# A change to a kernel

A Trainium2 kernel in raw Bass. Each change is traced through the code before it is run; then its result is given, and at the end why.

## The inputs

From the reference program:

~~~python
kernel_name = 'mk_perceiver_d1_seqx_r4_23d271'
~~~

The reference program's inputs, by name, type and shape:

~~~text
x: float32 [1, 128, 256]
ctx_1024: float32 [1, 12544, 256]
L0_xattn_Wq: float32 [256, 512]
L0_xattn_bq: float32 [512]
L0_xattn_Wk: float32 [256, 512]
L0_xattn_bk: float32 [512]
L0_xattn_Wv: float32 [256, 256]
L0_xattn_bv: float32 [256]
L0_xattn_Wo: float32 [256, 256]
L0_xattn_bo: float32 [256]
L0_xattn_pos_bias: float32 [1, 16, 1, 1]
L0_attn_W_in: float32 [256, 1024]
L0_attn_conv_w: float32 [512, 1, 4]
L0_attn_W_x: float32 [512, 32]
L0_attn_W_dt: float32 [16, 512]
L0_attn_b_dt: float32 [512]
L0_attn_W_Bp: float32 [16, 512]
L0_attn_D_param: float32 [512]
L0_attn_W_out: float32 [512, 256]
L0_ffn_k0: bool [512, 1024]
L0_ffn_k1: bool [1024, 1024]
L0_ffn_k2: bool [1024, 256]
L0_ffn_s0: float32 []
L0_ffn_s1: float32 []
L0_ffn_s2: float32 []
~~~

## The kernel

This version passes the check below. Parts that the changes do not touch are left out, as marked.

~~~python
import math
from contextlib import ExitStack
import concourse.bass as bass
from concourse import mybir
FP32 = mybir.dt.float32
BF16 = mybir.dt.bfloat16
U8 = mybir.dt.uint8
I32 = mybir.dt.int32
ACT = mybir.ActivationFunctionType
ALU = mybir.AluOpType
AX = mybir.AxisListType
P = 128
D = 256
DK = D // P
H = 16
R = 32
DH = D // H
VW = DH + 1
TOPK = 32
S_LEN = 12544
TC = 7
TW = TC * P
HW = TW // 2
NT = S_LEN // TW
SUB = HW // 2
NSUB = TW // SUB
G = H * R // P
# ... lines 28 to 34 stand in the diff
TAPS = 4
F1 = 1024
# ... lines 37 to 42 stand in the diff
        def sb(name, shape, dt=FP32):
            return ctx.enter_context(nc.sbuf_tensor(name, shape, dt))
        def pb(name, shape):
            return ctx.enter_context(nc.psum_tensor(name, shape, FP32))
        def sem(name):
            return ctx.enter_context(nc.semaphore(name))
# ... lines 49 to 64 stand in the diff
        xn = sb("xn", [P, D])
        xnT = sb("xnT", [P, DK, P])
        att = sb("att", [P, D])
        wo = sb("wo", [P, DK, D])
        bo_bc = sb("bo_bc", [P, D])
        ident = sb("ident", [P, P])
# ... lines 71 to 75 left out
        pos = sb("pos", [P, H])
        nbias = sb("nbias", [P, 2])
        thr = sb("thr", [P, 2])
        rowmax = sb("rowmax", [P, 2])
# ... lines 80 to 86 stand in the diff
        wbp = sb("wbp", [DS, DI])
# ... lines 88 to 126 stand in the diff
        x1nT = room(D).rearrange("p (k n) -> p k n", k=DK)
# ... lines 128 to 147 stand in the diff
        w1b = wb[:, o1:o2].rearrange("p (k n) -> p k n", k=K1R)
        w2b = wb[:, o2:o2 + K2R * D].rearrange("p (k n) -> p k n", k=K2R)
        psA = [pb(f"psA{i}", [P, 2, 512]) for i in range(2)]
        psT = pb("psT", [P, 2, 512])
# ... lines 152 to 157 stand in the diff
        s_id = sem("identity_ready")
        s_one = sem("ones_ready")
        s_ln = sem("ln_chain")
        s_sq = sem("ln_sqrt")
# ... lines 162 to 167 left out
        s_qw = sem("q_rows_written")
# ... lines 169 to 173 left out
        s_r = sem("key_rest_ready")
        s_k2 = sem("key_part2_ready")
        s_k3 = sem("key_part3_ready")
        s_kw = [sem(f"key_rows_written{g}") for g in range(G)]
        s_vm = sem("values_projected")
        s_v = sem("values_ready")
        s_kin = [sem(f"key_tile_in{i}") for i in range(KRING)]
        s_mm = sem("scores_in_psum")
        s_cp = sem("scores_in_sbuf")
        s_exp = sem("exp_ready")
# ... lines 184 to 193 stand in the diff
        s_fl = sem("flag_ready")
# ... lines 195 to 208 stand in the diff
            "z_taken", "output")}
        s_out = sem("output_written")
        block = ctx.enter_context(nc.Block())
# ... lines 212 to 214 left out
        def scalar_tail(act):
            def wait(n):
                act.wait_ge(T[n], 1)
            def f(dst, src, func, done, **kw):
                nc.scalar.activation(dst, src, func, **kw).then_inc(T[done], 1)
            wait("att_turned")
            f(flat(attT), psM[:, 0:D], ACT.Copy, "attT_ready")
            wait("var1")
            f(rstd[:, 0:1], mv[:, 1:2], ACT.Sqrt, "std1")
            wait("x1n_turned")
# ... lines 225 to 238 left out
            f(flat(x2nT), psM[:, 0:D], ACT.Copy, "x2nT_ready")
        def tensor_tail(pe):
            def turn_rows(src, ready, done):
                pe.wait_ge(*ready)
# ... lines 243 to 249 stand in the diff
            last.then_inc(T["wo_done"], 1)
            turn_rows(x1n, (T["x1n_ready"], 1), "x1n_turned")
            pe.wait_ge(T["x1nT_ready"], 1)
            pe.wait_ge(s_w3, 32)
            for j, done in enumerate(("xc_done", "z_done")):
                for c in range(CI):
                    for k in range(DK):
                        col = j * DI + c * P
                        last = nc.tensor.matmul(psA[j][:, 0, c * P:(c + 1) * P], w_in[:, k, col:col + P], x1nT[:, k, :],
                                                start=(k == 0), stop=(k == DK - 1))
                last.then_inc(T[done], 1)
            pe.wait_ge(T["u_ready"], 1)
            for j in range(2):
                for c in range(CI):
                    last = nc.tensor.matmul(psM[0:DS, j * P:(j + 1) * P], wx[:, c, j * DS:(j + 1) * DS], u[:, c, :],
                                            start=(c == 0), stop=(c == CI - 1))
            last.then_inc(T["low_rank_done"], 1)
            pe.wait_ge(T["xp_ready"], 1)
            for j, (w, done) in enumerate(((wdt, "dt_done"), (wbp, "bp_done"))):
                for c in range(CI):
                    last = nc.tensor.matmul(psT[:, j, c * P:(c + 1) * P], w[:, c * P:(c + 1) * P], xp[0:DS, j, :],
# ... lines 271 to 273 left out
            for c in range(CI):
                last = nc.tensor.matmul(psO[:, 0:D], y[:, c, :], w_out[:, c, :], start=(c == 0), stop=(c == CI - 1))
# ... lines 276 to 292 left out
            for k in range(K2R):
                for i in range(3):
                    last = nc.tensor.matmul(psO[:, 0:D], hp[2][i][:, k * P:(k + 1) * P], w2b[:, k, :],
                                            start=(k == 0 and i == 0), stop=(k == K2R - 1 and i == 2))
            last.then_inc(T["ffn2_done"], 1)
        def vector_tail(dve):
            cnt = [0]
            def link(ins):
                cnt[0] += 1
                ins.then_inc(s_dv, 1)
                dve.wait_ge(s_dv, cnt[0])
# ... lines 304 to 309 left out
            def norm(src, dst, var, std, ready):
                link(V.bn_stats(stats[:, :], src))
                link(V.bn_aggr(mv[:, :], stats[:, :]))
                V.tensor_scalar(mv[:, 1:2], mv[:, 1:2], EPS, None, ALU.add).then_inc(T[var], 1)
                dve.wait_ge(T[std], 1)
# ... lines 315 to 320 stand in the diff
            norm(x1, x1n, "var1", "std1", "x1n_ready")
            dve.wait_ge(T["xc_done"], 1)
            link(V.tensor_copy(xpad[:, :, TAPS:], psA[0][:, 0, :].rearrange("p (c n) -> p c n", c=CI)))
            src = None
            for j in range(TAPS):
                dst = conv if j % 2 else conv2
# ... lines 327 to 387 left out
        def _(sp):
# ... lines 389 to 397 left out
            sp.dma_start(wv, a["L0_xattn_Wv"].rearrange("(k p) n -> p k n", p=P)).then_inc(s_wload, 16)
            sp.wait_ge(s_qp, 2)
            places = {(0, 0): 0, (1, 0): 0, (2, 0): 0, (3, 0): 1, (0, 1): 2, (1, 1): 1, (2, 1): 1, (3, 1): 3}
            for (s, b), i in places.items():
                src = (qpart + [qzero])[i].rearrange("p (g q) -> p g q", g=G)
                sp.dma_start(qry_parts[:, :, s, b, :], src).then_inc(s_qw, 16)
            sp.wait_ge(s_qw, 16 * len(places))
            sp.dma_start(qstack[:, :, :, :], qry_rows.rearrange("(h p) b q -> p h b q", p=P)).then_inc(s_qs, 16)
            def key_writes(t, last=False):
                for g in range(G):
# ... lines 408 to 410 left out
                    sp.wait_ge(s_k1, u + 1)
                    sp.dma_start(key_parts[rows, 0, cols], part1[g]).then_inc(s_kw[g], 16)
                    sp.dma_start(key_parts[rows, 3, cols], part1[g]).then_inc(s_kw[g], 16)
                    sp.wait_ge(s_k2, u + 1)
# ... lines 415 to 429 stand in the diff
            for t in range(KRING):
                stream(0, t)
            for t in range(KRING, NT):
                sp.wait_ge(s_mm, t - KRING + 1)
                stream(0, t)
            with sp.Fori(1, H) as h:
                for t in range(NT):
                    sp.wait_ge(s_mm, h * NT + (t - KRING + 1))
                    stream(h, t)
# ... lines 439 to 445 stand in the diff
            sp.wait_ge(T["output"], 1)
            sp.dma_start(out[0], fin).then_inc(s_out, 16)
            sp.wait_ge(s_out, 16)
        @block.gpsimd
        def _(pool):
            nc.gpsimd.memset(ident[:, :], 0.0).then_inc(s_id, 1)
            nc.gpsimd.memset(ones[:, :], 1.0).then_inc(s_one, 1)
# ... lines 453 to 477 stand in the diff
        @block.scalar
        def _(act):
            def bcast(dst, src, n):
                act.dma_start(dst, src.rearrange("(o n) -> o n", o=1).broadcast_to([P, n])).then_inc(s_ld, 16)
            def cols(dst, src):
                act.dma_start(dst, src.rearrange("(g p) -> p g", p=P), allow_slow_non_contiguous=True).then_inc(s_ld, 16)
# ... lines 484 to 495 left out
            for i in range(3):
                act.dma_start(sc[:, i:i + 1], a[f"L0_ffn_s{i}"].rearrange("(o n) -> o n", o=1)
                              .broadcast_to([P, 1])).then_inc(s_ld, 16)
# ... lines 499 to 501 left out
            nc.scalar.activation(xnT[:, :, :], psM[:, 0:D].rearrange("p (k n) -> p k n", k=DK),
                                 ACT.Copy).then_inc(s_xc, 1)
            act.wait_ge(s_ld, 16 * (SMALL + 1))
            def take_ctxT(t, i, k):
                act.wait_ge(s_tp, 2 * t + k + 1)
                if k == 0:
                    act.wait_ge(s_vm, TC * t)
                nc.scalar.activation(ctxT[i][:, k, :], psTf[:, 0:TW], ACT.Copy).then_inc(s_ct, 1)
            def take_part1(t, g):
                u = G * t + g
                act.wait_ge(s_kp, u + 1)
                if not (isinstance(t, int) and t == 0):
# ... lines 514 to 519 stand in the diff
                take_part1(t, 0)
                if more:
# ... lines 522 to 527 stand in the diff
                key_tile(t, t, True)
            with act.Fori(1, NT // 2 - 1) as i:
                for j in range(2):
# ... lines 531 to 583 stand in the diff
            for k in range(DK):
                last = nc.tensor.transpose(psM[:, k * P:(k + 1) * P], xn[:, k * P:(k + 1) * P], ident[:, :])
            last.then_inc(s_xt, 1)
            pe.wait_ge(s_xc, 1)
            pe.wait_ge(s_wload, 48)
            for g in range(G):
                for k in range(DK):
                    last = nc.tensor.matmul(psO[:, g * P:(g + 1) * P], wq[:, k, g * P:(g + 1) * P], xnT[:, k, :],
                                            start=(k == 0), stop=(k == DK - 1))
            last.then_inc(s_qm, 1)
            def turn_ctx(t, i, k):
                if k == 0:
                    n = (t // 2 + 1) if isinstance(t, int) else None
                    pe.wait_ge(s_ctx[i], 16 * n if n is not None else 8 * (t - i) + 16)
                pe.wait_ge(s_ct, 2 * t + k)
                for c in range(TC):
                    last = nc.tensor.transpose(psTf[:, c * P:(c + 1) * P], ctx_sb[i][:, c, k * P:(k + 1) * P],
                                               ident[:, :])
                last.then_inc(s_tp, 1)
            def project_keys(t, i, g):
# ... lines 604 to 606 left out
                for a_ in range(2):
                    for k in range(DK):
                        last = nc.tensor.matmul(psA[g % 2][:, a_, 0:HW], wk[:, k, g * P:(g + 1) * P],
# ... lines 610 to 612 left out
            def project_values(t, i):
                for c in range(TC):
# ... lines 615 to 620 left out
                    for k in range(DK):
                        last = nc.tensor.matmul(bank[:, 0:D], ctxT[i][:, k, c * P:(c + 1) * P], wv[:, k, :],
                                                start=(k == 0), stop=(k == DK - 1))
                    last.then_inc(s_vm, 1)
            def key_tile(t, i, more):
                if more:
                    turn_ctx(t + 1, 1 - i, 0)
                project_keys(t, i, 0)
                if more:
                    turn_ctx(t + 1, 1 - i, 1)
                for g in range(1, G):
                    project_keys(t, i, g)
                project_values(t, i)
# ... lines 634 to 643 left out
            def score_tile(hA, t):
                n = hA * NT + t
                pe.wait_ge(s_kin[t % KRING], 16 * (2 * hA + t // KRING + 1))
                if not (isinstance(hA, int) and n < 2):
                    pe.wait_ge(s_cp, n - 1)
                for a_ in range(2):
                    cols = kring[:, (t % KRING) * TW + a_ * HW:(t % KRING) * TW + (a_ + 1) * HW]
                    for b in range(2):
                        lhsT = qstack[:, hA, b, :] if isinstance(hA, int) else qstack[:, bass.ds(hA, 1), b, :]\
# ... lines 653 to 717 stand in the diff
            dve.wait_ge(s_sq, 1)
            link(nc.vector.reciprocal(rstd[:, 1:2], rstd[:, 0:1]))
            nc.vector.tensor_scalar(xn[:, :], x0[:, :], mv[:, 0:1], rstd[:, 1:2], ALU.subtract,
                                    ALU.mult).then_inc(s_xn, 1)
            dve.wait_ge(s_qm, 1)
            for g in range(G):
                q = nc.vector.tensor_scalar(qf[:, g * P:(g + 1) * P], psO[:, g * P:(g + 1) * P], bq[:, g:g + 1],
                                            1.0 / math.sqrt(R), ALU.add, ALU.mult)
                link(q)
            link(nc.vector.tensor_copy(qpart[0], qf))
            link(nc.vector.tensor_tensor(out=qrest, in0=qf, in1=qpart[0], op=ALU.subtract))
# ... lines 729 to 736 stand in the diff
                    if not (isinstance(t, int) and u < 2):
                        dve.wait_ge(s_k3, u - 1)
                    nc.vector.scalar_tensor_tensor(
                        out=rest[g % 2].rearrange("p (a n) -> p a n", a=2), in0=psA[g % 2][:, :, 0:HW],
                        scalar=bk[:, g:g + 1], in1=part1[g].rearrange("p (a n) -> p a n", a=2),
                        op0=ALU.add, op1=ALU.subtract).then_inc(s_r, 1)
# ... lines 743 to 811 stand in the diff
                    ins.then_inc(s_gen, 1)
                    dve.wait_ge(s_gen, cnt[0])
                def fold(src):
                    chain(nc.vector.tensor_copy(merge[:, TOPK:TOPK + SUB], src))
                    for r in range(TOPK // 8):
                        chain(nc.vector.max(top[:, 8 * r:8 * r + 8], merge[:, :]))
                        chain(nc.vector.match_replace(merge[:, :], top[:, 8 * r:8 * r + 8], merge[:, :], NEG))
                    chain(nc.vector.tensor_copy(merge[:, 0:TOPK], top[:, :]))
                    dve.sem_clear(s_gen)
                    cnt[0] = 0
                chain(nc.vector.memset(merge[:, 0:TOPK], NEG))
# ... lines 823 to 853 stand in the diff
    import concourse.bacc as _bacc
    from concourse import mybir as _mybir
    from concourse.bass_utils import run_bass_kernel_spmd as _run
# ... lines 857 to 868 left out
~~~

## The check

Each version is built for the chip and then run in the instruction-level simulator with its race detector on. The run must end, and the outputs must be finite and agree with the reference within bounds. A version can fail by a data race, a semaphore race, a deadlock, NaN or inf, wrong values, a read of memory that it has not written, or a refusal by the build. The simulator fills memory that was never written with NaN and refuses most reads of bytes that still belong to an earlier tile. The race detector takes semaphore waits and drains, with what follows from them, as order. Queue order serves between TensorE's matmuls and transposes, except in the row-tile case below; on another engine it does not order a compute instruction's write after an earlier compute instruction's read, whatever the distance. It also counts as data races, when nothing orders them, two engines on one PSUM bank and 32-partition quadrant, reads included; two matmuls from different row tiles of one tiling mode into one bank and quadrant; and two Pool instructions in which different Q7 cores both read or both write the same 16 partitions, the cores being counted from each operand's start partition. A wait on an engine's compute instruction covers its earlier compute instructions. Most reads of SBUF or PSUM bytes last written under another tensor's name are refused, padding included.

## Change 1, to the kernel above

~~~diff
--- before.py
+++ after.py
@@ -28,7 +28,10 @@
 NSPLIT = 4
 KRING = 7
 C0 = 4
-C1 = TC - C0
+QUAD = 32
+NQ = P // QUAD
+HELPED = (1, 4, 7, 10, 13)
+NHELP = len(HELPED)
 DI = 512
 DS = 16
 CI = DI // P
@@ -37,6 +40,7 @@
 NEG = -3.0e38
 EPS = 1e-5
 LINKS = 11
+FLAG_T = 9
 def perceiver_block(nc, a, out):
     ctx = ExitStack()
     with ctx:
@@ -49,16 +53,17 @@
         key_rows = nc.dram_tensor("key_rows", (H * R * NSPLIT, S_LEN), BF16, kind="Internal").ap()
         key_parts = key_rows.rearrange("(n s) c -> n s c", s=NSPLIT)
         qry_rows = nc.dram_tensor("qry_rows", (H * R * NSPLIT, 2, P), BF16, kind="Internal").ap()
+        value_rows = nc.dram_tensor("value_rows", (H, P, S_LEN // P * VW), FP32, kind="Internal").ap()
         qry_parts = qry_rows.rearrange("(g p s) b q -> p g s b q", g=G, s=NSPLIT)
-        values = sb("values", [P, S_LEN // P, H * VW])
-        values4 = values[:, :, :].rearrange("p c (h w) -> p c h w", w=VW)
-        scores = sb("scores", [P, NT * TW])
+        scores2 = sb("scores", [P, 2, NT * TW])
+        vhead = sb("vhead", [P, 2, S_LEN // P, VW])
+        outT = sb("outT", [P, H + 1, P])
+        select = sb("select", [P, VW])
         kring = sb("kring", [P, KRING * TW], BF16)
         probs = sb("probs", [P, 2, TW])
-        pt0 = sb("pt0", [P, C0 * P])
-        pt1 = sb("pt1", [P, C1 * P])
+        pt = sb("pt", [P, 2, TW])
         qstack = sb("qstack", [P, H, 2, P], BF16)
-        cand = sb("cand", [P, NT * NSUB * 8])
+        cand = sb("cand", [P, 2, NT * NSUB * 8])
         merge = sb("merge", [P, TOPK + SUB])
         top = sb("top", [P, TOPK])
         x0 = sb("x0", [P, D])
@@ -80,7 +85,7 @@
         flag = sb("flag", [P, 2])
         flag_i = sb("flag_i", [1, 1], I32)
         ones = sb("ones", [P, 1])
-        rsum = sb("rsum", [P, 1])
+        rsum = sb("rsum", [P, H])
         cw = sb("cw", [P, CI, TAPS])
         wx = sb("wx", [P, CI, 2 * DS])
         wdt = sb("wdt", [DS, DI])
@@ -88,39 +93,34 @@
         bdt = sb("bdt", [P, CI])
         dpar = sb("dpar", [P, CI])
         sc = sb("sc", [P, 3])
-        def view(base, at, n):
-            return base[:, at:at + n]
-        ctx_sb = [view(scores, i * TC * D, TC * D).rearrange("p (c d) -> p c d", c=TC) for i in range(2)]
-        at = 2 * TC * D
-        ctxT = [view(scores, at + i * DK * TW, DK * TW).rearrange("p (k n) -> p k n", k=DK) for i in range(2)]
-        at += 2 * DK * TW
-        rest = [view(scores, at + i * TW, TW) for i in range(2)]
-        at += 2 * TW
+        sflat = scores2[:, :, :].rearrange("p a n -> p (a n)")
+        at = [0]
+        def view(base, lo, n):
+            return base[:, lo:lo + n]
+        def place(n):
+            v = view(sflat, at[0], n)
+            at[0] += n
+            return v
         half = TW // 2
-        part1 = [view(scores, at + g * half, half).bitcast(BF16) for g in range(G)]
-        at += G * half
-        pflat = probs[:, :, :].rearrange("p a n -> p (a n)")
-        wk = view(pflat, 0, DK * G * P).rearrange("p (k n) -> p k n", k=DK)
-        wv = view(pflat, DK * G * P, DK * D).rearrange("p (k n) -> p k n", k=DK)
-        part2 = [view(kring[:, :], g * TW, TW) for g in range(G)]
-        part3 = [pt0[:, 0:half].bitcast(BF16), view(kring[:, :], 4 * TW, TW), view(kring[:, :], 5 * TW, TW),
-                 view(kring[:, :], 6 * TW, TW)]
-        bv_bc = view(scores, at, D)
-        at += D
-        wq = view(scores, at, DK * G * P).rearrange("p (k n) -> p k n", k=DK)
-        at += DK * G * P
-        assert at <= NT * TW, at
-        vflat = values[:, :, :].rearrange("p c n -> p (c n)")
-        qf = view(vflat, 0, G * P)
-        qrest = view(vflat, G * P, G * P)
-        qpart = [view(vflat, (2 + i) * G * P, G * P // 2).bitcast(BF16) for i in range(3)]
-        qzero = view(vflat, 5 * G * P, G * P // 2).bitcast(BF16)
+        ctx_sb = [place(TC * D).rearrange("p (c d) -> p c d", c=TC) for _ in range(2)]
+        ctxT = [place(DK * TW).rearrange("p (k n) -> p k n", k=DK) for _ in range(2)]
+        rest = [place(TW) for _ in range(2)]
+        part1, part2, part3 = [[place(half).bitcast(BF16) for _ in range(G)] for _ in range(3)]
+        vtile = [place(H * TC * VW).rearrange("p (h c w) -> p h c w", h=H, c=TC) for _ in range(2)]
+        wk = place(DK * G * P).rearrange("p (k n) -> p k n", k=DK)
+        wv = place(DK * D).rearrange("p (k n) -> p k n", k=DK)
+        wq = place(DK * G * P).rearrange("p (k n) -> p k n", k=DK)
+        bv_bc = place(D)
+        qf, qrest = place(G * P), place(G * P)
+        qpart = [place(G * P // 2).bitcast(BF16) for _ in range(3)]
+        qzero = place(G * P // 2).bitcast(BF16)
+        assert at[0] <= 2 * NT * TW, at
         kflat = kring[:, :].bitcast(FP32)
         w_in = view(kflat, 0, DK * 2 * DI).rearrange("p (k n) -> p k n", k=DK)
         w_out = view(kflat, DK * 2 * DI, CI * D).rearrange("p (k n) -> p k n", k=CI)
         vt = [0]
         def room(n):
-            v = view(vflat, vt[0], n)
+            v = view(sflat, NT * TW + vt[0], n)
             vt[0] += n
             return v
         x1, x1n, x2, x2n, fin = room(D), room(D), room(D), room(D), room(D)
@@ -128,20 +128,23 @@
         x2nT = room(D).rearrange("p (k n) -> p k n", k=DK)
         attT = room(D).rearrange("p (k n) -> p k n", k=DK)
         xpad = room(CI * (P + TAPS)).rearrange("p (c n) -> p c n", c=CI)
+        mark = vt[0]
         c4 = lambda: room(CI * P).rearrange("p (c n) -> p c n", c=CI)
         z_sb, conv, conv2, u, e1, e2, dt, sp, absd, keep, hs, y, bp, ub, sz = [c4() for _ in range(15)]
         xp = room(2 * P).rearrange("p (b n) -> p b n", b=2)
         FT = F1 // P
+        assert vt[0] <= NT * TW
+        vt[0] = mark
         f32h = [room(FT * P) for _ in range(2)]
         frest = room(FT * P)
         hp = [[room(FT * P // 2).bitcast(BF16) for _ in range(3)] for _ in range(3)]
-        assert vt[0] <= (S_LEN // P) * H * VW
+        assert vt[0] <= NT * TW
         K0R, K1R, K2R = 2 * D // P, F1 // P, F1 // P
         w8n = (K0R * F1 + K1R * F1 + K2R * D) // 4
-        w8 = view(scores, 0, w8n).bitcast(U8)
+        w8 = view(sflat, 0, w8n).bitcast(U8)
         wbn = (K0R * F1 + K1R * F1 + K2R * D) // 2
         W8T = -(-w8n // TW)
-        wb = view(scores, W8T * TW, wbn).bitcast(BF16)
+        wb = view(sflat, W8T * TW, wbn).bitcast(BF16)
         assert W8T * TW + wbn <= NT * TW
         o1, o2 = K0R * F1, (K0R + K1R) * F1
         w0b = wb[:, 0:o1].rearrange("p (k n) -> p k n", k=K0R)
@@ -152,6 +155,7 @@
         psTf = psT[:, :, :].rearrange("p a n -> p (a n)")
         psO = pb("psO", [P, 512])
         psM = pb("psM", [P, 512])
+        psH = (psO, psM)
         s_ld = sem("small_loads")
         s_ctx = [sem(f"ctx_in{i}") for i in range(2)]
         s_wload = sem("weights_in")
@@ -184,10 +188,12 @@
         s_msk = sem("masked_ready")
         s_t0 = sem("probsT_bank0")
         s_t1 = sem("probsT_bank1")
-        s_e0 = sem("pt0_ready")
-        s_e1 = sem("pt1_ready")
-        s_pv0 = sem("pv_part0")
-        s_pv1 = sem("pv_part1")
+        s_e0 = sem("pt_from_scalar")
+        s_e1 = sem("pt_from_vector")
+        s_pv = sem("weighted_sum_added")
+        s_vw = [sem(f"values_written{i}") for i in range(2)]
+        s_vin = [sem(f"values_in{i}") for i in range(2)]
+        s_sel = sem("select_ready")
         s_max = sem("candidates_ready")
         s_lk = sem("threshold_chain")
         s_thr = sem("threshold_ready")
@@ -195,14 +201,13 @@
         s_fs = sem("flag_summed")
         s_fi = sem("flag_int_ready")
         s_gen = sem("general_path_chain")
-        s_rc = sem("rowsum_inverse")
         s_oev = sem("head_output_taken")
         s_w3 = sem("state_weights_in")
         s_w8 = sem("ffn_bytes_in")
         s_wb = sem("ffn_weights_ready")
         s_dv = sem("tail_vector_chain")
         T = {n: sem(n) for n in (
-            "att_turned", "attT_ready", "wo_done", "var1", "std1", "x1n_ready", "x1n_turned", "x1nT_ready",
+            "sums_done", "att_ready", "att_turned", "attT_ready", "wo_done", "var1", "std1", "x1n_ready", "x1n_turned", "x1nT_ready",
             "xc_done", "z_done", "conv_ready", "u_exp", "z_exp", "u_ready", "low_rank_done", "xp_ready", "dt_done",
             "bp_done", "abs_ready", "dt_exp", "dt_exp1", "dt_ln", "y_ready", "mix_done", "var2", "std2", "x2n_ready",
             "x2n_turned", "x2nT_ready", "in_parts", "ffn0_done", "h0_parts", "ffn1_done", "h1_parts", "ffn2_done",
@@ -243,7 +248,12 @@
                 for k in range(DK):
                     last = nc.tensor.transpose(psM[:, k * P:(k + 1) * P], src[:, k * P:(k + 1) * P], ident[:, :])
                 last.then_inc(T[done], 1)
-            turn_rows(att, (s_oev, H + 1), "att_turned")
+            pe.wait_ge(s_oev, H + 2)
+            for h in range(H):
+                last = nc.tensor.matmul(psA[0][:, 0, h * VW:(h + 1) * VW], outT[:, h + 1, :], select[:, :],
+                                        start=True, stop=True)
+            last.then_inc(T["sums_done"], 1)
+            turn_rows(att, (T["att_ready"], 1), "att_turned")
             pe.wait_ge(T["attT_ready"], 1)
             for k in range(DK):
                 last = nc.tensor.matmul(psO[:, 0:D], attT[:, k, :], wo[:, k, :], start=(k == 0), stop=(k == DK - 1))
@@ -315,6 +325,12 @@
                 link(V.reciprocal(rstd[:, 1:2], rstd[:, 0:1]))
                 V.tensor_scalar(dst, src, mv[:, 0:1], rstd[:, 1:2], ALU.subtract, ALU.mult).then_inc(T[ready], 1)
             link(V.memset(flat(xpad), 0.0))
+            dve.wait_ge(T["sums_done"], 1)
+            sums = psA[0][:, 0, 0:H * VW].rearrange("p (h w) -> p h w", w=VW)
+            link(V.reciprocal(rsum[:, :], sums[:, :, DH:VW].rearrange("p h w -> p (h w)")))
+            V.tensor_tensor(out=att[:, :].rearrange("p (h d) -> p h d", h=H), in0=sums[:, :, 0:DH],
+                            in1=rsum[:, :].rearrange("p (h w) -> p h w", w=1).broadcast_to([P, H, DH]),
+                            op=ALU.mult).then_inc(T["att_ready"], 1)
             dve.wait_ge(T["wo_done"], 1)
             link(V.tensor_tensor(out=x1, in0=psO[:, 0:D], in1=bo_bc[:, :], op=ALU.add))
             link(V.tensor_tensor(out=x1, in0=x1, in1=x0[:, :], op=ALU.add))
@@ -415,15 +431,24 @@
                     sp.dma_start(key_parts[rows, 1, cols], part2[g]).then_inc(s_kw[g], 16)
                     sp.wait_ge(s_k3, u + 1)
                     sp.dma_start(key_parts[rows, 2, cols], part3[g]).then_inc(s_kw[g], 16)
+            def value_writes(t, i):
+                sp.wait_ge(s_v, TC * (t + 1))
+                sp.dma_start(value_rows[:, :, bass.ds(t * TC * VW, TC * VW)].rearrange("h p n -> p h n"),
+                             vtile[i].rearrange("p h c w -> p h (c w)")).then_inc(s_vw[i], 16)
             with sp.Fori(0, NT // 2 - 1) as i:
                 for j in range(2):
                     key_writes(2 * i + j)
+                    value_writes(2 * i + j, j)
                     sp.wait_ge(s_tp, 2 * (2 * i + j + 1))
                     load_ctx(2 * i + j + 2, j)
             for t in range(NT - 2, NT):
                 key_writes(t)
+                value_writes(t, t % 2)
             for g in range(G):
                 sp.wait_ge(s_kw[g], 4 * 16 * NT)
+            for i in range(2):
+                sp.wait_ge(s_vw[i], 16 * NT // 2)
+                sp.dma_start(vhead[:, i, :, :].rearrange("p c w -> p (c w)"), value_rows[i]).then_inc(s_vin[i], 16)
             def stream(h, t):
                 sp.dma_start(kring[:, (t % KRING) * TW:(t % KRING + 1) * TW],
                              key_rows[bass.ds(h * P, P), t * TW:(t + 1) * TW]).then_inc(s_kin[t % KRING], 16)
@@ -439,7 +464,7 @@
             sp.wait_ge(s_mm, H * NT)
             sp.dma_start(w_in, a["L0_attn_W_in"].rearrange("(k p) n -> p k n", p=P)).then_inc(s_w3, 16)
             sp.dma_start(w_out, a["L0_attn_W_out"].rearrange("(k p) n -> p k n", p=P)).then_inc(s_w3, 16)
-            sp.wait_ge(s_msk, (H - 1) * NT + W8T)
+            sp.wait_ge(s_msk, (H - 2) * NT + W8T)
             for k, lo, rows, n in (("L0_ffn_k0", 0, K0R, F1), ("L0_ffn_k1", o1, K1R, F1), ("L0_ffn_k2", o2, K2R, D)):
                 sp.dma_start(w8[:, lo:lo + rows * n].rearrange("p (k n) -> p k n", k=rows),
                              a[k].rearrange("(k p) n -> p k n", p=P)).then_inc(s_w8, 16)
@@ -453,25 +478,27 @@
             pool.wait_ge(s_id, 1)
             nc.gpsimd.affine_select(out=ident[:, :], in_=ident[:, :], compare_op=ALU.not_equal, fill=1.0, base=0,
                                     pattern=[[-1, P]], channel_multiplier=1).then_inc(s_id, 1)
-            pool.wait_ge(s_qw, 16 * 8)
-            nc.gpsimd.memset(values4[:, :, :, DH:VW], 1.0).then_inc(s_one, 1)
-            def split(t, g):
-                u = G * t + g
-                pool.wait_ge(s_r, u + 3)
-                if not isinstance(t, int):
+            for i in range(2):
+                nc.gpsimd.memset(vtile[i][:, :, :, DH:VW], 1.0).then_inc(s_one, 1)
+            def third_part(t, g):
+                pool.wait_ge(s_k2, G * t + g + 1)
+                if not (isinstance(t, int) and t == 0):
                     pool.wait_ge(s_kw[g], 64 * t)
-                    pool.nop(nofuse=True)
-                nc.gpsimd.tensor_copy(part2[g], rest[g % 2]).then_inc(s_k2, 1)
-                pool.wait_ge(s_k2, u + 1)
                 nc.gpsimd.tensor_tensor(out=part3[g], in0=rest[g % 2], in1=part2[g],
                                         op=ALU.subtract).then_inc(s_k3, 1)
             for g in range(G):
-                split(0, g)
+                third_part(0, g)
             with pool.Fori(1, NT) as t:
                 for g in range(G):
-                    split(t, g)
+                    third_part(t, g)
+            with pool.Fori(0, (H - 2) // 2) as i:
+                for j in range(2):
+                    pool.wait_ge(s_pv, (2 * i + j + 1) * NT + 2)
+                    pool.dma_start(vhead[:, j, :, :].rearrange("p c w -> p (c w)"),
+                                   value_rows[bass.ds(2 * i + j + 2, 1)].rearrange("o p n -> (o p) n"))\
+                        .then_inc(s_vin[j], 16)
             pool.wait_ge(s_w8, 48)
-            pool.wait_ge(s_msk, H * NT)
+            pool.wait_ge(s_msk, (H - 1) * NT)
             for lo, n in ((0, o1), (o1, o2 - o1), (o2, K2R * D)):
                 nc.gpsimd.tensor_scalar(wb[:, lo:lo + n], w8[:, lo:lo + n], 2.0, -1.0, ALU.mult,
                                         ALU.add).then_inc(s_wb, 1)
@@ -514,6 +541,9 @@
                     act.wait_ge(s_kw[g], 64 * t)
                 nc.scalar.activation(part1[g].rearrange("p (a n) -> p a n", a=2), psA[g % 2][:, :, 0:HW],
                                      ACT.Identity, bias=bk[:, g:g + 1]).then_inc(s_k1, 1)
+            def take_part2(t, g):
+                act.wait_ge(s_r, G * t + g + 3)
+                nc.scalar.activation(part2[g], rest[g % 2], ACT.Copy).then_inc(s_k2, 1)
             def key_tile(t, i, more):
                 if more:
                     take_ctxT(t + 1, 1 - i, 0)
@@ -522,6 +552,8 @@
                     take_ctxT(t + 1, 1 - i, 1)
                 for g in range(1, G):
                     take_part1(t, g)
+                    take_part2(t, g - 1)
+                take_part2(t, G - 1)
             take_ctxT(0, 0, 0)
             take_ctxT(0, 0, 1)
             for t in range(2):
@@ -531,53 +563,60 @@
                     key_tile(2 * i + j, j, True)
             key_tile(NT - 2, 0, True)
             key_tile(NT - 1, 1, False)
-            def copy_scores(hA, t):
+            def copy_scores(hA, par, t):
                 n = hA * NT + t
                 act.wait_ge(s_mm, n + 1)
-                if not (isinstance(hA, int) and hA == 0):
-                    act.wait_ge(s_msk, n - NT + 1)
+                if not (isinstance(hA, int) and hA < 2):
+                    act.wait_ge(s_msk, n - 2 * NT + 1)
                 elif t == 0:
                     act.wait_ge(s_vm, TC * (NT + 1))
                     act.wait_ge(s_v, TC * NT)
                     for g in range(G):
                         act.wait_ge(s_kw[g], 64 * NT)
-                nc.scalar.activation(scores[:, t * TW:(t + 1) * TW].rearrange("p (a n) -> p a n", a=2),
+                    for i in range(2):
+                        act.wait_ge(s_vw[i], 8 * NT)
+                nc.scalar.activation(scores2[:, par, t * TW:(t + 1) * TW].rearrange("p (a n) -> p a n", a=2),
                                      psA[t % 2][:, :, 0:HW], ACT.Copy).then_inc(s_cp, 1)
-            def exps(hB, t):
+            def exps(hB, par, t):
                 m = hB * NT + t
                 if t == 0:
                     act.wait_ge(s_thr, hB + 1)
                 act.wait_ge(s_t1, m + 1)
-                nc.scalar.activation(probs[:, t % 2, :], scores[:, t * TW:(t + 1) * TW], ACT.Exp,
-                                     bias=nbias[:, 0:1]).then_inc(s_exp, 1)
-            def take_pt0(hB, t):
+                nc.scalar.activation(probs[:, t % 2, :], scores2[:, par, t * TW:(t + 1) * TW], ACT.Exp,
+                                     bias=nbias[:, par:par + 1]).then_inc(s_exp, 1)
+            def take_pt(hB, t):
                 m = hB * NT + t
-                act.wait_ge(s_t0, m + 1)
-                act.wait_ge(s_pv0, m + 1)
-                nc.scalar.activation(pt0[:, :], psT[:, 0, 0:C0 * P], ACT.Copy).then_inc(s_e0, 1)
-            def head(hB, hA):
+                act.wait_ge(s_pv, m + 1)
+                if t in HELPED:
+                    act.wait_ge(s_t0, m + 1)
+                    nc.scalar.activation(pt[:, t % 2, 0:C0 * P], psT[:, 0, 0:C0 * P], ACT.Copy).then_inc(s_e0, 1)
+                else:
+                    act.wait_ge(s_t1, m + 3)
+                    nc.scalar.activation(pt[:, t % 2, :], psTf[:, 0:TW], ACT.Copy).then_inc(s_e0, 1)
+            def head(hB, hA, par):
                 if hB is not None:
-                    exps(hB, 0)
+                    exps(hB, par, 0)
                 for t in range(NT):
                     if hB is not None and t + 1 < NT:
-                        exps(hB, t + 1)
+                        exps(hB, par, t + 1)
                     if hA is not None:
-                        copy_scores(hA, t)
+                        copy_scores(hA, par, t)
                     if hB is not None:
-                        take_pt0(hB, t)
-            head(None, 0)
-            with act.Fori(0, H - 1) as h:
-                head(h, h + 1)
-            head(H - 1, None)
+                        take_pt(hB, t)
+            for par in range(2):
+                head(None, par, par)
+            with act.Fori(0, H // 2 - 1) as i:
+                for par in range(2):
+                    head(2 * i + par, 2 * i + par + 2, par)
+            for par in range(2):
+                head(H - 2 + par, None, par)
             scalar_tail(act)
         @block.tensor
         def _(pe):
             pe.sem_inc(s_vm, TC)
             pe.sem_inc(s_t1, 2)
-            pe.sem_inc(s_pv0, 1)
-            pe.sem_inc(s_pv1, 1)
+            pe.sem_inc(s_pv, 2)
             pe.sem_inc(s_e0, 1)
-            pe.sem_inc(s_e1, 1)
             pe.sem_inc(s_oev, 1)
             pe.wait_ge(s_id, 2)
             pe.wait_ge(s_xn, 1)
@@ -653,65 +692,73 @@
                             .rearrange("p o q -> p (o q)")
                         last = nc.tensor.matmul(psA[t % 2][:, a_, 0:HW], lhsT, cols, start=(b == 0), stop=(b == 1))
                 last.then_inc(s_mm, 1)
-            def turn(hB, t, part):
+            def turn(hB, t):
                 m = hB * NT + t
-                lo, n, s_e, s_t = ((0, C0, s_e0, s_t0), (C0, C1, s_e1, s_t1))[part]
-                if part == 0:
-                    pe.wait_ge(s_msk, m + 1)
-                pe.wait_ge(s_e, m + 1)
-                for c in range(n):
-                    last = nc.tensor.transpose(psT[:, part, c * P:(c + 1) * P],
-                                               probs[:, t % 2, (lo + c) * P:(lo + c + 1) * P], ident[:, :])
-                last.then_inc(s_t, 1)
-            def weigh(hB, t, part):
+                pe.wait_ge(s_msk, m + 1)
+                pe.wait_ge(s_e0, m + 1)
+                if t - 1 in HELPED:
+                    pe.wait_ge(s_e1, hB * NHELP + HELPED.index(t - 1) + 1)
+                elif t == 0 and not (isinstance(hB, int) and hB == 0) and NT - 1 in HELPED:
+                    pe.wait_ge(s_e1, hB * NHELP + 1)
+                for c in range(TC):
+                    last = nc.tensor.transpose(psTf[:, c * P:(c + 1) * P], probs[:, t % 2, c * P:(c + 1) * P],
+                                               ident[:, :])
+                    if c == C0 - 1:
+                        last.then_inc(s_t0, 1)
+                last.then_inc(s_t1, 1)
+            def weigh(hB, par, t):
                 m = hB * NT + t
-                lo, n, s_e, s_pv, pt = ((0, C0, s_e0, s_pv0, pt0), (C0, C1, s_e1, s_pv1, pt1))[part]
-                pe.wait_ge(s_e, m + 2)
-                if part == 0 and t == 0:
+                pe.wait_ge(s_e0, m + 2)
+                if t in HELPED:
+                    pe.wait_ge(s_e1, hB * NHELP + HELPED.index(t) + 2)
+                if t == 0:
                     pe.wait_ge(s_oev, hB + 1)
-                for c in range(n):
-                    v = values[:, t * TC + lo + c, :]
-                    v = v[:, hB * VW:(hB + 1) * VW] if isinstance(hB, int) else v[:, bass.ds(hB * VW, VW)]
-                    last = nc.tensor.matmul(psO[:, 0:VW], pt[:, c * P:(c + 1) * P], v,
-                                            start=(t == 0 and part == 0 and c == 0),
-                                            stop=(t == NT - 1 and part == 1 and c == n - 1))
+                    pe.wait_ge(s_vin[par], 16 * (hB + 2 - par) // 2 if isinstance(hB, int) else 8 * (hB + 2 - par))
+                for c in range(TC):
+                    q = c % NQ
+                    last = nc.tensor.matmul(psH[par][QUAD * q:QUAD * q + VW, 0:P], vhead[:, par, t * TC + c, :],
+                                            pt[:, t % 2, c * P:(c + 1) * P], start=(t == 0 and c < NQ),
+                                            stop=(t == NT - 1 and c >= TC - NQ))
                 last.then_inc(s_pv, 1)
-            def head(hB, hA):
+            def sum_flags(hT, par):
+                pe.wait_ge(s_fl, hT + 1)
+                nc.tensor.matmul(psH[par][0:1, 2 * P:2 * P + 1], flag[:, 0:1], ones[:, :], start=True, stop=True)\
+                    .then_inc(s_fs, 1)
+            def head(hB, hA, hT, par):
                 if hA is not None:
                     score_tile(hA, 0)
                 for t in range(NT):
                     if hB is not None:
-                        turn(hB, t, 0)
+                        turn(hB, t)
                     if hA is not None and t + 1 < NT:
                         score_tile(hA, t + 1)
-                    if hB is not None:
-                        if t > 0:
-                            weigh(hB, t - 1, 1)
-                        turn(hB, t, 1)
-                        weigh(hB, t, 0)
+                    if hB is not None and t > 0:
+                        weigh(hB, par, t - 1)
+                    if hT is not None and t == FLAG_T:
+                        sum_flags(hT, 1 - par)
                 if hB is not None:
-                    weigh(hB, NT - 1, 1)
-                if hA is not None:
-                    pe.wait_ge(s_fl, hA + 1)
-                    nc.tensor.matmul(psM[0:1, 0:1], flag[:, 0:1], ones[:, :], start=True, stop=True)\
-                        .then_inc(s_fs, 1)
+                    weigh(hB, par, NT - 1)
             pe.wait_ge(s_v, TC * NT)
-            pe.wait_ge(s_one, 2)
             pe.wait_ge(s_qs, 16)
-            head(None, 0)
-            with pe.Fori(0, H - 1) as h:
-                head(h, h + 1)
-            head(H - 1, None)
+            head(None, 0, None, 0)
+            head(None, 1, 0, 1)
+            with pe.Fori(0, H // 2 - 1) as i:
+                for par in range(2):
+                    head(2 * i + par, 2 * i + par + 2, 2 * i + par + 1, par)
+            head(H - 2, None, H - 1, 0)
+            head(H - 1, None, None, 1)
             tensor_tail(pe)
         @block.vector
         def _(dve):
             dve.sem_inc(s_r, 2)
+            dve.sem_inc(s_e1, 1)
             n_ln = [0]
             def link(ins):
                 n_ln[0] += 1
                 ins.then_inc(s_ln, 1)
                 dve.wait_ge(s_ln, n_ln[0])
             dve.wait_ge(s_ld, 16 * (SMALL + 1))
+            dve.wait_ge(s_id, 2)
             link(nc.vector.bn_stats(stats[:, :], x0[:, :]))
             link(nc.vector.bn_aggr(mv[:, :], stats[:, :]))
             nc.vector.tensor_scalar(mv[:, 1:2], mv[:, 1:2], EPS, None, ALU.add).then_inc(s_sv, 1)
@@ -729,8 +776,13 @@
             link(nc.vector.tensor_copy(qpart[1], qrest))
             nc.vector.tensor_tensor(out=qpart[2], in0=qrest, in1=qpart[1], op=ALU.subtract).then_inc(s_qp, 1)
             nc.vector.memset(qzero, 0.0).then_inc(s_qp, 1)
-            dve.wait_ge(s_qw, 16 * 8)
-            def key_tile(t):
+            link(nc.vector.tensor_tensor(out=select[:, :], in0=ident[:, 0:VW], in1=ident[:, QUAD:QUAD + VW], op=ALU.add))
+            for q in range(2, NQ):
+                link(nc.vector.tensor_tensor(out=select[:, :], in0=select[:, :],
+                                             in1=ident[:, QUAD * q:QUAD * q + VW], op=ALU.add))
+            dve.sem_inc(s_sel, 1)
+            dve.wait_ge(s_one, 3)
+            def key_tile(t, i):
                 for g in range(G):
                     u = G * t + g
                     dve.wait_ge(s_k1, u + 1)
@@ -743,69 +795,86 @@
                 for c in range(TC):
                     w = TC * t + c
                     dve.wait_ge(s_vm, w + 1 + TC)
-                    dst = values4[:, w, :, 0:DH] if isinstance(t, int) else \
-                        values4[:, bass.ds(w, 1), :, 0:DH].rearrange("p o h d -> p (o h) d")
-                    nc.vector.tensor_tensor(out=dst, in0=(psO, psM)[c % 2][:, 0:D].rearrange("p (h d) -> p h d", h=H),
+                    if c == 0 and not (isinstance(t, int) and t < 2):
+                        dve.wait_ge(s_vw[i], 8 * (t - i))
+                    nc.vector.tensor_tensor(out=vtile[i][:, :, c, 0:DH], in0=(psO, psM)[c % 2][:, 0:D].rearrange("p (h d) -> p h d", h=H),
                                             in1=bv_bc.rearrange("p (h d) -> p h d", h=H), op=ALU.add)\
                         .then_inc(s_v, 1)
-            key_tile(0)
-            with dve.Fori(1, NT) as t:
-                key_tile(t)
-            def mask(hB, t):
+            for t in range(2):
+                key_tile(t, t)
+            with dve.Fori(1, NT // 2) as i:
+                for j in range(2):
+                    key_tile(2 * i + j, j)
+            def mask(hB, par, t):
                 m = hB * NT + t
                 dve.wait_ge(s_exp, m + 1)
-                nc.vector.scalar_tensor_tensor(out=probs[:, t % 2, :], in0=scores[:, t * TW:(t + 1) * TW],
-                                               scalar=thr[:, 0:1], in1=probs[:, t % 2, :], op0=ALU.is_ge,
+                nc.vector.scalar_tensor_tensor(out=probs[:, t % 2, :], in0=scores2[:, par, t * TW:(t + 1) * TW],
+                                               scalar=thr[:, par:par + 1], in1=probs[:, t % 2, :], op0=ALU.is_ge,
                                                op1=ALU.mult).then_inc(s_msk, 1)
-            def take_candidates(hA, t):
+            def take_candidates(hA, par, t):
                 n = hA * NT + t
                 dve.wait_ge(s_cp, n + 1)
                 dve.nop(nofuse=True)
                 for j in range(NSUB):
                     i = t * NSUB + j
-                    last = nc.vector.max(cand[:, 8 * i:8 * i + 8], scores[:, t * TW + j * SUB:t * TW + (j + 1) * SUB])
+                    last = nc.vector.max(cand[:, par, 8 * i:8 * i + 8],
+                                         scores2[:, par, t * TW + j * SUB:t * TW + (j + 1) * SUB])
                 last.then_inc(s_max, 1)
-            def take_pt1(hB, t):
+            def help_pt(hB, t):
                 m = hB * NT + t
                 dve.wait_ge(s_t1, m + 3)
-                dve.wait_ge(s_pv1, m + 1)
-                nc.vector.tensor_copy(pt1[:, :], psT[:, 1, 0:C1 * P]).then_inc(s_e1, 1)
-            def threshold(hA):
+                dve.wait_ge(s_pv, m + 1)
+                nc.vector.tensor_copy(pt[:, t % 2, C0 * P:TW], psT[:, 1, 0:TW - C0 * P]).then_inc(s_e1, 1)
+            def threshold_steps(hT, par):
+                c = cand[:, par, :]
                 step = [0]
-                def chain(ins):
+                def done():
+                    dve.wait_ge(s_lk, hT * LINKS + step[0])
+                    dve.nop(nofuse=True)
+                def count(ins):
                     step[0] += 1
                     ins.then_inc(s_lk, 1)
-                    dve.wait_ge(s_lk, hA * LINKS + step[0])
+                def bound():
+                    dve.wait_ge(s_max, (hT + 1) * NT)
+                    count(nc.vector.tensor_reduce(flag[:, 1:2], c.rearrange("p (s e) -> p s e", e=8)[:, :, 7:8]
+                                                  .rearrange("p s e -> p (s e)"), AX.X, ALU.max))
+                def largest(r):
+                    done()
+                    count(nc.vector.max(top[:, 8 * r:8 * r + 8], c))
+                def remove(r):
+                    done()
+                    count(nc.vector.match_replace(c, top[:, 8 * r:8 * r + 8], c, NEG))
+                def raise_flag():
+                    dve.wait_ge(s_lk, hT * LINKS + step[0])
+                    nc.vector.tensor_tensor(out=flag[:, 0:1], in0=flag[:, 1:2], in1=top[:, TOPK - 1:TOPK],
+                                            op=ALU.is_ge).then_inc(s_fl, 1)
+                def read_flag():
+                    dve.wait_ge(s_fs, hT + 1)
+                    nc.vector.tensor_copy(flag_i[:, :], psH[par][0:1, 2 * P:2 * P + 1]).then_inc(s_fi, 1)
+                def finish():
+                    dve.wait_ge(s_fi, hT + 1)
                     dve.nop(nofuse=True)
-                def both(*ins):
-                    for i in ins[:-1]:
-                        i.then_inc(s_lk, 1)
-                        step[0] += 1
-                    chain(ins[-1])
-                dve.wait_ge(s_max, (hA + 1) * NT)
-                chain(nc.vector.tensor_reduce(flag[:, 1:2], cand[:, :].rearrange("p (s e) -> p s e", e=8)[:, :, 7:8]
-                                              .rearrange("p s e -> p (s e)"), AX.X, ALU.max))
+                    flagged = dve.value_load(flag_i[0:1, 0:1], min_val=0, max_val=P)
+                    with dve.If(flagged > 0):
+                        general_threshold(par)
+                    pcol = pos[:, hT:hT + 1] if isinstance(hT, int) else pos[:, bass.ds(hT, 1)]
+                    count(nc.vector.tensor_copy(thr[:, par:par + 1], top[:, TOPK - 1:TOPK]))
+                    count(nc.vector.tensor_tensor(out=rowmax[:, 0:1], in0=top[:, 0:1], in1=pcol, op=ALU.add))
+                    dve.wait_ge(s_lk, hT * LINKS + step[0])
+                    assert step[0] == LINKS - 1, step[0]
+                    nc.vector.tensor_tensor(out=nbias[:, par:par + 1], in0=pcol, in1=rowmax[:, 0:1],
+                                            op=ALU.subtract).then_inc(s_lk, 1)
+                    dve.wait_ge(s_lk, (hT + 1) * LINKS)
+                    dve.sem_inc(s_thr, 1)
+                steps = [bound]
                 for r in range(TOPK // 8):
-                    chain(nc.vector.max(top[:, 8 * r:8 * r + 8], cand[:, :]))
+                    steps.append(lambda r=r: largest(r))
                     if r + 1 < TOPK // 8:
-                        chain(nc.vector.match_replace(cand[:, :], top[:, 8 * r:8 * r + 8], cand[:, :], NEG))
-                nc.vector.tensor_tensor(out=flag[:, 0:1], in0=flag[:, 1:2], in1=top[:, TOPK - 1:TOPK],
-                                        op=ALU.is_ge).then_inc(s_fl, 1)
-                dve.wait_ge(s_fs, hA + 1)
-                nc.vector.tensor_copy(flag_i[:, :], psM[0:1, 0:1]).then_inc(s_fi, 1)
-                dve.wait_ge(s_fi, hA + 1)
-                dve.nop(nofuse=True)
-                flagged = dve.value_load(flag_i[0:1, 0:1], min_val=0, max_val=P)
-                with dve.If(flagged >= 0):
-                    general_threshold()
-                pcol = pos[:, hA:hA + 1] if isinstance(hA, int) else pos[:, bass.ds(hA, 1)]
-                nc.vector.tensor_copy(thr[:, 0:1], top[:, TOPK - 1:TOPK]).then_inc(s_lk, 1)
-                step[0] += 1
-                chain(nc.vector.tensor_tensor(out=rowmax[:, 0:1], in0=top[:, 0:1], in1=pcol, op=ALU.add))
-                assert step[0] == LINKS - 1, step[0]
-                chain(nc.vector.tensor_tensor(out=nbias[:, 0:1], in0=pcol, in1=rowmax[:, 0:1], op=ALU.subtract))
-                dve.sem_inc(s_thr, 1)
-            def general_threshold():
+                        steps.append(lambda r=r: remove(r))
+                steps.append(raise_flag)
+                assert len(steps) == FLAG_T
+                return steps, read_flag, finish
+            def general_threshold(par):
                 cnt = [0]
                 def chain(ins):
                     cnt[0] += 1
@@ -823,31 +892,39 @@
                 dve.sem_clear(s_gen)
                 cnt[0] = 0
                 with dve.Fori(0, NT * NSUB) as i:
-                    fold(scores[:, bass.ds(i * SUB, SUB)])
-            def take_output(hB):
-                dve.wait_ge(s_pv1, (hB + 1) * NT + 1)
-                nc.vector.reciprocal(rsum[:, :], psO[:, DH:VW]).then_inc(s_rc, 1)
-                dve.wait_ge(s_rc, hB + 1)
-                dst = att[:, hB * DH:(hB + 1) * DH] if isinstance(hB, int) else att[:, bass.ds(hB * DH, DH)]
-                nc.vector.tensor_scalar(dst, psO[:, 0:DH], rsum[:, :], None, ALU.mult).then_inc(s_oev, 1)
-            def head(hB, hA):
+                    fold(scores2[:, par, bass.ds(i * SUB, SUB)])
+            def take_output(hO, par):
+                dve.wait_ge(s_pv, hO * NT + 2)
+                dst = outT[:, hO, :] if isinstance(hO, int) else \
+                    outT[:, bass.ds(hO, 1), :].rearrange("p o q -> p (o q)")
+                nc.vector.tensor_copy(dst, psH[par][:, 0:P]).then_inc(s_oev, 1)
+            def head(hB, hA, hT, par):
+                steps, read_flag, finish = threshold_steps(hT, 1 - par) if hT is not None else ([], None, None)
                 for t in range(NT):
                     if hB is not None:
-                        mask(hB, t)
+                        mask(hB, par, t)
+                        if t == 1:
+                            take_output(hB, 1 - par)
                     if hA is not None and t > 0:
-                        take_candidates(hA, t - 1)
-                    if hB is not None:
-                        take_pt1(hB, t)
+                        take_candidates(hA, par, t - 1)
+                    if t < len(steps):
+                        steps[t]()
+                    if hT is not None and t == FLAG_T + 2:
+                        read_flag()
+                    if hT is not None and t == FLAG_T + 3:
+                        finish()
+                    if hB is not None and t in HELPED:
+                        help_pt(hB, t)
                 if hA is not None:
-                    take_candidates(hA, NT - 1)
-                if hB is not None:
-                    take_output(hB)
-                if hA is not None:
-                    threshold(hA)
-            head(None, 0)
-            with dve.Fori(0, H - 1) as h:
-                head(h, h + 1)
-            head(H - 1, None)
+                    take_candidates(hA, par, NT - 1)
+            head(None, 0, None, 0)
+            head(None, 1, 0, 1)
+            with dve.Fori(0, H // 2 - 1) as i:
+                for par in range(2):
+                    head(2 * i + par, 2 * i + par + 2, 2 * i + par + 1, par)
+            head(H - 2, None, H - 1, 0)
+            head(H - 1, None, None, 1)
+            take_output(H, 1)
             vector_tail(dve)
 def kernel(**inputs):
     import numpy as _np
~~~

### Trace

1. Hunks in order.
- Constants: NHELP 5, FLAG_T 9, QUAD 32; C1 is gone.
- Buffers: `scores2` with two halves, `vhead`, `outT`, `select`, `pt`, two-way `cand`, DRAM `value_rows`; a `place` layout; tail rooms in half 1; w8 and wb in half 0.
- Semaphores: `s_pv`, `s_vw`, `s_vin`, `s_sel`; `s_rc` removed.
- Tail: sums through `select` into psA[0], then `att`.
- SP: `value_writes`, then `vhead` loads. Pool: ones columns, `third_part`, `vhead` reloads.
- ACT: `take_part2`, `take_pt`. PE: `turn`, four-quadrant `weigh`, `sum_flags`.
- DVE: `help_pt`, threshold steps spread over tiles, `If(flagged > 0)`.

2. Space. NT is 14 and TW is 896. The places sum as 3584+3584+1792+5376+3808+1024+512+1024+256+1024+768+256 = 23008, against 25088. Tail rooms peak at 10512 of 12544. wb ends at 3584+7168 = 10752. The named SBUF tensors come to roughly 175 KiB, below the 208 KiB usable, so no refusal is seen there.

3. Operands of `weigh`. The output is `psH[par][QUAD * q:QUAD * q + VW, 0:P]`, that is 17 partitions from 0, 32, 64 or 96, which are column-tile starts. At t=0, c=0..3 start quadrants 0..3; c=4,5,6 accumulate into 0,1,2. The Trainium skill's PSUM page limits a `first_mm` clear to the written quadrants, so the starts do not harm one another. K is 128 throughout, so there is one row tile.

4. Does `take_output` read unwritten rows such as 17..31? psO was filled by the query projection over all partitions, and psM by the xn transposes. They are stale but finite. `select` holds zeros on those rows, since it sums `ident` columns 32q..32q+16. outT slot 0 receives leftovers, and the tail reads only `h + 1`.

5. Probability ring. `s_t1` starts at 2, so `exps` waiting for m+1 means turn m-2 is done, which frees its probs slot. `s_pv` starts at 2, so `take_pt` at m+1 means weigh m-2 is done. `weigh` waits for `s_e0` at m+2, which includes take m.

6. Is `turn` one short on `s_e1`? For head 0, t=2 it waits for 0*5+0+1 = 1, which the initial `dve.sem_inc(s_e1, 1)` alone meets, so help_pt(1) is not covered by that wait. However turn(2) also has `pe.wait_ge(s_msk, m + 1)`, and mask(2) follows help_pt(1) on the Vector engine. The wait covers earlier instructions of that engine, so bank 1 of psT is safe. The t=0 case closes through mask(hB,0) in the same way.

7. Flag path. `raise_flag` is step 8, PE sums at t=9, `read_flag` comes at t=11 and `finish` at t=12. The bank is psH[1-par], taken at t=1 of the same head. The next head's first weigh into that bank follows mask(hB+1,0), which follows read_flag. Chain count: bound 1, four maxima, three removals, two copies give 10 = LINKS-1, and the assert holds. The `flag`, `top` and `thr` rewrites come after waits on later Vector instructions.

8. `flagged > 0` takes the general path only when a subtile may hide candidates; otherwise `top` from cand is exact. The values are unaffected.

9. Scores overwrite. `copy_scores(hA, par, t)` waits for `s_msk` at n-2*NT+1, which is mask(hA-2, t) in the same half. The first trips wait for `s_v`, `s_kw` and both `s_vw` at 112, before the setup views are reused.

10. Key split. `take_part2` waits for `s_r` u+3, with 2 preset. Pool waits for `s_k2`, DVE for `s_k3`. ACT waits in take_part1 for `s_kw` 64t before part1[g] and so before part2[g]. No cycle appears.

11. Values out. `value_writes(t, i)` writes, for every head, columns t*119..t*119+118 of `value_rows`, counting on `s_vw[t % 2]`. Even tiles count on s_vw[0], odd ones on s_vw[1]; each finally reaches 7*16 = 112. The DVE reuse wait `8 * (t - i)` for t=13 is 96, which covers odd tiles up to 11.

12. Values in: who orders the first load? The lines are `for i in range(2):` `sp.wait_ge(s_vw[i], 16 * NT // 2)` and then `sp.dma_start(vhead[:, i, :, :]..., value_rows[i])`. On trip i=0, SP waits only for s_vw[0] at 112, which is the even tiles. The DMA then reads all of value_rows[0], 98*17 columns, odd tiles included. Tile 13 was written under s_vw[1], and its DMA was issued just before these waits. The wait for s_vw[1] comes on trip i=1, after that load has been issued.

13. Does another wait cover the write of tile 13? The `s_kw[g]` waits at 896 count only key DMAs, issued before value_writes(13). `s_v` covers production of vtile[1], not its DMA. The DVE wait at 96 stops at tile 11. Both DMAs are issued by SP, but the DMA page says two DMAs on one queue are not ordered; a read can see stale data, and only the full completion count orders them. So columns 1547..1665 of value_rows[0] are written by one DMA and read by another with nothing between.

14. Remaining reloads. Pool waits for `s_pv` at (head+1)*14+2 before refilling its slot; `s_vin` reaches 128 for heads 14 and 15, as the waits ask. By then the second trip's wait has covered s_vw[1]. The w8 load waits for 14*14+4 masks and wb for 210; both free half 0. `s_oev` ends at 18 = H+2.

15. Weighing. The semaphore rings, banks and layouts hold. The load of value_rows[0] against the last odd value write is unordered on every schedule: no wait or drain orders the two. Stale or NaN values would be a schedule-dependent consequence. The forecast is a data race in DRAM on `value_rows`, met at the start of the attention phase.

Verdict before the run: it fails with a data race (chance of passing: 5 in 100).

### Result

The version failed with a data race.

~~~text
RaceCondition: Single-core race (core 0)
READ(value_rows) without proper synchronization with prior op WRITE(value_rows) that updates values_written1 to 112, but this READ only waited on values_written1 >= 96. Both are SDMA packets (numbered per (queue, engine) ring, over the whole run, in the order their producers registered them): prior is packets on HWDGE queue of SP (qSPDynamicHW) engines 0,1,2,3,4,5,6,7,8,9,10,11,12,13,14,15 (#264 on engine 0); current is packets on HWDGE queue of SP (qSPDynamicHW) engines 0,1,2,3,4,5,6,7,8,9,10,11,12,13,14,15 (#265 on engine 0): same ring (engine 0), but no packet from #264 up to (not including [cut]
Prior Instruction I-385 :  SP DMACopy wait:S[values_ready]>=98 out=[dt.float32@value_rows_set+1547:[[1666, 128], [213248, 16], [1, 119]]] in=[dt.float32@scores_set+16240:[[25088, 128], [119, 16], [1, 119]]] queue=qSPDynamicHW mode=Copy oob_is_err=True cce_op=AluOpType.bypass single_packet=False ant_dge_precooked=True  update:S[values_written1]+=16
Current Instruction I-391 :  SP DMACopy wait:S[values_written0]>=112 out=[dt.float32@vhead_set:[[3332, 128], [1, 1666]]] in=[dt.float32@value_rows_set:[[1666, 128], [1, 1666]]] queue=qSPDynamicHW mode=Copy oob_is_err=True cce_op=AluOpType.bypass single_packet=False ant_dge_precooked=True  update:S[values_in0]+=16
~~~

## Trying a fix

Steps 12 and 13 found this fault. The prior WRITE, I-385, is tile 13's value write, which raises `values_written1` from 96 to 112. The current READ, I-391, is the first `vhead` load, waiting only for `values_written0` at 112. Waiting for both final counts before either load orders the loads after every value write. The message is cut.

~~~diff
--- before.py
+++ after.py
@@ -449,4 +449,5 @@
             for i in range(2):
                 sp.wait_ge(s_vw[i], 16 * NT // 2)
+            for i in range(2):
                 sp.dma_start(vhead[:, i, :, :].rearrange("p c w -> p (c w)"), value_rows[i]).then_inc(s_vin[i], 16)
             def stream(h, t):
~~~

SP now waits for `s_vw[0]` and `s_vw[1]` at 112 before issuing either load, so every value write has landed. All fourteen writes are issued earlier, so no cycle arises, and no count or space total changes. Pool's reloads inherit the order through `s_vin` and `s_pv`. The remaining risk is a later fault that the first one hid, in the attention phase or where the tail rooms restart at `mark`. Chance of passing: 83 in 100.

The patched version stopped with an error in the simulator.

~~~text
RuntimeError: Attempt to update semaphore #147 values_in0 in software dma but it must start at 0 and instead its value is 16
~~~

### A second try, on top of the first

The run no longer reports the race on `value_rows`, so the first fault is gone and one that it hid now shows. The message says that a software DMA meets `values_in0` at 16, where it must start at 0. SP, a hardware queue, adds 16 to each `s_vin[i]` with its first `vhead` load. Pool, a software queue, then adds 16 to the same `s_vin[j]`, first after `s_pv` reaches 1 * 14 + 2 = 16. The change gave both producers one semaphore; `values_in1` has the same fault. The Trainium skill's DMA page asks for a dedicated semaphore that is 0 at its first DMA use. Either Pool's reloads get semaphores of their own, or one queue makes all loads. Letting Pool issue the first two loads also, after both `s_vw` waits, keeps the counts that `weigh` asks for.

~~~diff
--- before.py
+++ after.py
@@ -447,8 +447,4 @@
             for g in range(G):
                 sp.wait_ge(s_kw[g], 4 * 16 * NT)
-            for i in range(2):
-                sp.wait_ge(s_vw[i], 16 * NT // 2)
-            for i in range(2):
-                sp.dma_start(vhead[:, i, :, :].rearrange("p c w -> p (c w)"), value_rows[i]).then_inc(s_vin[i], 16)
             def stream(h, t):
                 sp.dma_start(kring[:, (t % KRING) * TW:(t % KRING + 1) * TW],
@@ -493,4 +489,8 @@
                 for g in range(G):
                     third_part(t, g)
+            for i in range(2):
+                pool.wait_ge(s_vw[i], 16 * NT // 2)
+            for i in range(2):
+                pool.dma_start(vhead[:, i, :, :].rearrange("p c w -> p (c w)"), value_rows[i]).then_inc(s_vin[i], 16)
             with pool.Fori(0, (H - 2) // 2) as i:
                 for j in range(2):
~~~

Both `s_vin` semaphores are now 0 at their first software DMA and count only Pool's loads: one plus seven per slot, 128 in all, as `weigh` asks. Pool waits for both `s_vw` at 112, so the first race stays closed, and SP's writes do not depend on these loads. ACT keeps its own `s_vw` waits. What remains is the simulator's treatment of repeated software increments in the loop, and later faults in the heads or the tail. Chance of passing: 80 in 100.

The patched version passed the check.

The run confirms both cures together in the simulator; the patched version was not run on a chip. It also settles the forecast's open point on repeated software increments in Pool's loop. The patch cures both faults: each `value_rows` row is written by all fourteen value writes, so no surplus order is added between writes and loads. SP gives up issuing the first two loads, which now stand behind Pool's `third_part` work. The printed lines show no further place to mend.

## Why change 1 failed

The deciding rule is the Trainium skill's DMA page: a DMA that reads what an earlier one wrote must wait for its full completion count, and a shared queue does not order them. Before the change the values stayed in SBUF, and the tensor engine's wait on `s_v` covered them; no DMA read them back.

The runs showed a second fault. By the same page, a DMA semaphore is to be dedicated and at 0 at its first DMA use. The simulator holds a software DMA's semaphore to that, so one count could not be started by SP's hardware queue and carried on by Pool's software queue. With all loads on Pool, each count has one kind of producer. By that page a chip could read stale value rows too (not run).

The trace in hindsight. The forecast was right, for the right cause. Steps 12 and 13 decided it, and the result bears out step 13 on same-queue order.

Step 14 counts the `vhead` loads correctly and its reloads are ordered as it says, but it missed that `s_vin` is raised first by SP and then by Pool. The race hid that refusal until the first try; the patched version removes it.

Step 7 has one false phrase, "two copies": `finish` counts one `tensor_copy` and one `tensor_tensor` add before the assert. The count of 10 stands.

Recounted, the other figures hold: 23008 of 25088, 10512, 10752, `s_oev` 18, `s_vin` 128. The SBUF total in step 2 is an estimate, since some tensors stand in left-out lines.

To carry over. When a change stages data through DRAM with writes counted on alternating semaphores, check that a load spanning all the writes is issued only after the full count of every one of those semaphores, by its own waits or by others that lead to it. A loop that issues the first load after the first wait does not give that. Check too that a semaphore which a software DMA raises is still 0 at its first use, and is not already raised by a hardware queue.
